# A change to a kernel

A Trainium2 kernel in raw Bass. Each change is traced through the code before it is run; then its result is given, and at the end why.

## The inputs

From the reference program:

~~~python
kernel_name = 'mk_seq_preln_d2_jaxref_r8_6e454f'
~~~

The reference program's inputs, by name, type and shape:

~~~text
L0_attn_x: float32 [8, 512, 128]
L0_attn_Wq: float32 [128, 128]
L0_attn_bq: float32 [128]
L0_attn_Wk: float32 [128, 128]
L0_attn_bk: float32 [128]
L0_attn_Wv: float32 [128, 128]
L0_attn_bv: float32 [128]
L0_attn_Wo: float32 [128, 128]
L0_attn_bo: float32 [128]
L0_attn_W1: float32 [128, 512]
L0_attn_b1: float32 [512]
L0_attn_W2: float32 [512, 128]
L0_attn_b2: float32 [128]
L0_attn_g1: float32 [128]
L0_attn_beta1: float32 [128]
L0_attn_g2: float32 [128]
L0_attn_beta2: float32 [128]
L0_ffn_Wr: float32 [128, 16]
L0_ffn_br: float32 [16]
L0_ffn_W1: float32 [16, 128, 512]
L0_ffn_b1: float32 [16, 512]
L0_ffn_W2: float32 [16, 512, 128]
L0_ffn_b2: float32 [16, 128]
L1_attn_w_qkv: float32 [384, 128]
L1_attn_b_qkv: float32 [384]
L1_attn_w1_write: float32 [64, 128]
L1_attn_w2_write: float32 [64, 128]
L1_attn_w1_read: float32 [64, 128]
L1_attn_w2_read: float32 [64, 128]
L1_attn_w_out: float32 [128, 128]
L1_attn_b_out: float32 [128]
L1_attn_decay_logits: float32 [16]
L1_attn_bias_scale: float32 [16]
L1_ffn_router_w: float32 [8, 128]
L1_ffn_w1: float32 [8, 512, 128]
L1_ffn_b1: float32 [8, 512]
L1_ffn_w2: float32 [8, 128, 512]
L1_ffn_b2: float32 [8, 128]
~~~

## The kernel

This version passes the check below. Parts that the changes do not touch are left out, as marked.

~~~python
from contextlib import ExitStack
import numpy as np
import concourse.bass as bass
from concourse import mybir
F32 = mybir.dt.float32
BF16 = mybir.dt.bfloat16
I32 = mybir.dt.int32
ALU = mybir.AluOpType
ACT = mybir.ActivationFunctionType
AX_X = mybir.AxisListType.X
P = 128
D = 128
B, S = 8, 512
T = S // P
H = 16
HD = D // H
QUAD = 4
F = 512
# ... lines 19 to 26 left out
CH = 2
CAP = TOK
ROW = D + 1
KR0 = STACK + 2
def sem(signal):
    return signal[0]
def per_turn(signal):
    return signal[1]
def turn(signal, i, n):
    return signal[0], i * signal[1] + (n + signal[2])
# ... lines 37 to 51 left out
def build(nc, ins, out):
    ctx = ExitStack()
    with ctx:
        def sb(name, shape, dt=F32):
            return ctx.enter_context(nc.sbuf_tensor(name, shape, dt))
        def dram(name, shape, dt):
            return nc.dram_tensor(name, shape, dt).ap()
        X = sb("X", [P, B * T, D])
# ... lines 60 to 63 left out
        XN = sb("XN", [P, T, D])
        YN = sb("YN", [P, T, D])
        YT = sb("YT", [P, S])
        stat = sb("stat", [P, T, 6])
        mv = sb("mv", [P, T, 2])
        ve = sb("ve", [P, T])
        rstd = sb("rstd", [P, T])
        common = dict(X=X, ident=ident, half=half, eps=eps, pad=pad, XN=XN, YN=YN, YT=YT, stat=stat, mv=mv, ve=ve, rstd=rstd)
# ... lines 72 to 86 left out
def load_inputs(nc, ins, c):
    loaded, made = c["loaded"], c["made"]
    with nc.Block() as block:
        @block.sync
        def _(sp):
            sp.dma_start(c["X"][:, :, :], ins["x"].rearrange("(n p) d -> p n d", p=P)).then_inc(loaded, 16)
# ... lines 93 to 103 left out
def norm_signals(sig, per):
    return {"stats": sig("norm_stats", T * per), "mean": sig("norm_mean", T * per),
            "eps_added": sig("norm_eps_added", per), "rstd": sig("norm_rstd", per), "out": sig("norm_out", T * per)}
def norm_measure(dve, c, norm, i, j, src):
    if j > 0:
        dve.wait_ge(*turn(norm["out"], i, j * T))
    for t in range(T):
        dve.bn_stats(c["stat"][:, t, :], src(t)).then_inc(sem(norm["stats"]), 1)
    dve.wait_ge(*turn(norm["stats"], i, (j + 1) * T))
    dve.memset(c["pad"][:, :], 0.0)
    for t in range(T):
# ... lines 115 to 120 stand in the diff
def norm_scale(dve, c, norm, i, j, dst, src):
    dve.wait_ge(*turn(norm["rstd"], i, j + 1))
# ... lines 123 to 128 stand in the diff
    sp.dma_start(parts_d[:, :, at:at + q1 - q0].rearrange("a p s -> p a s"), src[0:parts_d.shape[1], :, q0:q1]
                 ).then_inc(sem(signal), 16)
def stack_left(sp, stack, parts_d, signal, first):
    _, n, columns = stack.shape
    src = parts_d.rearrange("a (d h) s -> (a d) (h s)", h=H)[:, first * columns:(first + n) * columns]
    sp.dma_start(stack, src.unsqueeze(1).to_broadcast([src.shape[0], PARTS, n * columns])).then_inc(sem(signal), 16)
def stack_right(sp, stack, parts_d, signal, first):
    rows, n, columns = stack.shape
    src = parts_d.rearrange("b (d h) s -> d b (h s)", h=H)[:, :, first * columns:(first + n) * columns]
    for a in range(PARTS):
        at = a * rows // PARTS
        sp.dma_start(stack[at:at + rows // PARTS], src).then_inc(sem(signal), 16)
class Route:
    def __init__(self, nc, ctx, c, tag, E):
        def sb(name, shape, dt=F32):
            return ctx.enter_context(nc.sbuf_tensor(f"{tag}_{name}", shape, dt))
        self.nc, self.tag, self.E, self.first = nc, tag, E, tag == "L0"
        self.x, self.ident, self.eps, self.half = c["X"], c["ident"], c["eps"], c["half"]
# ... lines 147 to 151 left out
        self.mv = sb("rmv", [P, T, 2])
        self.ve = sb("rve", [P, T])
        self.rstd = sb("rrstd", [P, T])
        self.pad = sb("rpad", [P, 1])
        self.XN = sb("XN", [P, T, CH, ROW])
# ... lines 157 to 188 left out
    def signals(self, sig):
# ... lines 190 to 192 left out
        self.turned, self.copied, self.logits = sig("r_turned"), sig("r_copied"), sig("r_logits")
        self.steps, self.exped, self.ranked = sig("r_steps", self.STEPS), sig("r_exped"), sig("r_ranked")
        self.go = sig("r_go")
    def constants(self, pool, made):
        exact = dict(allow_small_or_imprecise_dtypes=True)
# ... lines 198 to 216 left out
    def tile_of(self, i, t):
        return self.x[:, bass.ds(i * T + t, 1), :].rearrange("p a d -> p (a d)")
    def take_stats(self, dve, i):
# ... lines 220 to 223 left out
        for t in range(T):
            dve.bn_aggr(self.mv[:, t, :], self.stat[:, t, :]).then_inc(sem(self.mean), 1)
    def root(self, pool, i):
        pool.wait_ge(*turn(self.mean, i, T))
        pool.tensor_tensor(self.ve[:, :], self.mv[:, :, 1], self.eps[:, :], ALU.add).then_inc(sem(self.eps_added), 1)
        pool.wait_ge(*turn(self.eps_added, i, 1))
        pool.tensor_tensor(self.rstd[:, :], self.ve[:, :], self.half[:, :], ALU.pow).then_inc(sem(self.rooted), 1)
    def scale(self, dve, i, ts, opening=False):
        if ts[0] == 0:
            dve.wait_ge(*turn(self.rooted, i, 1))
            dve.wait_ge(*turn(self.turned, i, 0))
            if not opening:
                dve.wait_ge(*turn((self.put, 16 * CH * T, 0), i, 0))
            dve.tensor_copy(self.XN[:, :, :, D:ROW].rearrange("p t k o -> p t (k o)").bitcast(I32),
                            self.dest[:, bass.ds(i * T, T), :]).then_inc(sem(self.scaled), 1)
        for t in ts:
            dve.tensor_scalar(self.XN[:, t, :, 0:D], over(self.tile_of(i, t), 1, CH), self.mv[:, t, 0:1],
                              self.rstd[:, t:t + 1], ALU.subtract, ALU.mult).then_inc(sem(self.scaled), 1)
    def turn_tokens(self, pe, i, bank):
        for t in range(T):
            last = pe.transpose(bank[:, t * P:(t + 1) * P], self.XN[:, t, 0, 0:D], self.ident[:, :])
        last.then_inc(sem(self.turned), 1)
    def copy_tokens(self, act, i, bank):
        act.wait_ge(*turn(self.turned, i, 1))
# ... lines 248 to 270 left out
    def choose(self, dve, i, part, bank):
# ... lines 272 to 277 left out
        at = bass.ds(i * T, T)
        top = [self.gate[:, k, at] if self.first else red[:, k, :] for k in range(CH)]
        def best(src, k, half):
            if half == 0:
                step(dve.tensor_reduce(top[k], src, AX_X, ALU.max))
                step(dve.tensor_tensor(eq, src, widen(top[k], E), ALU.is_equal))
# ... lines 284 to 334 left out
    def put_rows(self, pool, i):
# ... lines 336 to 338 left out
        for k in range(CH):
            for t in range(T):
                pool.indirect_dma_start(self.x_d, bass.IndirectOffsetOnAxis(self.place_i[:, k, t:t + 1], 0),
                                        self.XN[:, t, k, :], None).then_inc(self.put, 16)
def layer0_attention(nc, ins, c, r, expert_w1, expert_w2):
    with ExitStack() as ctx:
        def sb(name, shape, dt=F32):
            return ctx.enter_context(nc.sbuf_tensor(f"a_{name}", shape, dt))
        signals, flags = [], []
        def sig(name, per=1, start=1):
            signals.append((ctx.enter_context(nc.semaphore(f"a_{name}")), per, start))
            return signals[-1]
# ... lines 351 to 359 left out
        X, XN, YN, YT, ident = c["X"], c["XN"], c["YN"], c["YT"], c["ident"]
# ... lines 361 to 383 left out
        identb = sb("identb", [P, P], BF16)
        PT = w2_rows.rearrange("p (j k s) -> p j k s", k=2, s=S)
        pvs = sb("pvs", [P, S])
        rec = sb("rec", [P, T, QUAD])
        AT = sb("AT", [P, T, D])
        ATT = sb("ATT", [P, S])
        XB = sb("XB", [P, B * T, D])
        XA = sb("XA", [P, T, D])
        XC = sb("XC", [P, T, D])
        ZN = sb("ZN", [P, T, D])
        ZT = sb("ZT", [P, S])
# ... lines 395 to 400 stand in the diff
        PC = ctx.enter_context(nc.psum_tensor("a_PC", [P, S], F32))
        ST = ctx.enter_context(nc.psum_tensor("a_ST", [P, 2, S], F32))
        PV = ctx.enter_context(nc.psum_tensor("a_PV", [P, S], F32))
# ... lines 404 to 409 stand in the diff
        filled, maxed = sig("filled", LOGITS), sig("maxed", LOGITS, 3)
        at_turned, attT = sig("at_turned"), sig("attT")
        wo, resid = sig("wo"), sig("resid")
        z_turned, zT = sig("z_turned"), sig("zT")
        hidden, relu = sig("hidden", FC), sig("relu", FC)
        ffn, summed_up = sig("ffn"), sig("summed_up")
        summed, high, rest, mid, low = (sig(name, 2) for name in ("summed", "high", "rest", "mid", "low"))
        q_stored, k_stored = sig("q_stored", 16), sig("k_stored", 16)
        stacked = [sig(f"stacked{g}", 16 * (1 + PARTS)) for g in range(NQ)]
        mhigh, mlow, mturned, mset = sig("mhigh", NQ), sig("mlow", NQ), sig("mturned", NQ), sig("mset", NQ)
        mstacked = sig("mstacked", 32 * NQ, 33)
# ... lines 421 to 424 left out
        biased, biased2, added = sig("biased"), sig("biased2"), sig("added")
        r.signals(sig)
        r_made, blanked, cleared = flag("r_made"), flag("blanked"), flag("cleared")
        EARLY = {26: [("turned", 0)], 27: [("projected", 0)], 28: [("projected", 1)], 31: [("projected", 2)]}
# ... lines 429 to 435 left out
        def pieces(u, tail, n1, n2, routed):
            return ([(kind, -2, n) for kind, n in ROUTE.get(u, []) if routed]
                    + [(kind, -1, n) for kind, n in TAIL.get(u, []) if tail]
                    + [(kind, 1, n) for kind, n in LATE.get(u, []) if n1]
                    + [(kind, 2, n) for kind, n in EARLY.get(u, []) if n2])
        readers = {"turned": (yT, lambda n: 1), "projected": (lifted, lambda n: n + 1), "v": (vdone, lambda n: 1),
# ... lines 442 to 445 left out
        def order_of(tail, n1, n2, routed, before):
            uses = [use for u in range(UNITS) for use in pieces(u, tail, n1, n2, routed)]
            return dict(zip(uses, [before] + uses))
        FIRST = [("turned", 1, 0)] + [("projected", 1, n) for n in range(4)] + [("v", 1, 0)]
        SECOND = [use for u in range(UNITS) for use in pieces(u, False, False, True, False)]
        opening = dict(zip(FIRST + SECOND, [None] + FIRST + SECOND))
# ... lines 452 to 462 left out
        closing = dict(zip(LAST, [("ffn", -2, 1)] + LAST))
# ... lines 464 to 477 left out
        def _(sp):
# ... lines 479 to 523 left out
            def run(i, tail, n1, n2, routed, prev):
# ... lines 525 to 550 left out
        def _(pool):
# ... lines 552 to 570 left out
                pool.tensor_tensor(part[:, z, 2, :], rot[:, z, 1, :], part[:, z, 1, :], ALU.subtract
                                   ).then_inc(sem(low), 1)
            def bias_tokens(i):
                norm_wait(pool, norm, i, 0)
                pool.tensor_tensor(XB[:, bass.ds(i * T, T), :], XN[:, :, :], over(bo[:, :], 1, T), ALU.add
                                   ).then_inc(sem(biased), 1)
            def bias_more(i):
                pool.wait_ge(*turn(resid, i, 1))
                pool.wait_ge(*turn(added, i, 0))
                pool.tensor_tensor(XC[:, :, :], XA[:, :, :], over(b2[:, :], 1, T), ALU.add).then_inc(sem(biased2), 1)
            def add_up(i):
                pool.wait_ge(*turn(summed_up, i, 1))
# ... lines 583 to 597 stand in the diff
                    rest_of(i + 1, 0)
                    spin(i + 1, 1)
                    low_of(i + 1, 0)
                    rest_of(i + 1, 1)
# ... lines 602 to 612 stand in the diff
                    add_up(i - 1)
                if n2:
                    spin(i + 2, 0)
                if tail:
# ... lines 617 to 622 stand in the diff
            r.root(pool, B - 1)
            r.put_rows(pool, B - 1)
            pool.wait_ge(*turn(added, B, 0))
        @block.scalar
        def _(act):
            act.wait_ge(weights, block_weights)
            def evacuate(use, i):
                kind, batch, n = use
                b = i + batch
                if kind == "turned":
                    act.wait_ge(*turn(turned, b, 1))
                    act.wait_ge(*turn(valued, b, 0))
                    act.activation(YT[:, :], PC[:, :], ACT.Identity, scale=cols[:, 4:5], bias=cols[:, 5:6]
                                   ).then_inc(sem(yT), 1)
                elif kind == "projected":
                    act.wait_ge(*turn(projected, b, n + 1))
                    act.wait_ge(*turn(low, b, 0))
                    act.activation(rot[:, n // 2, n % 2, :], PC[:, :], ACT.Identity, bias=cols[:, n:n + 1]
                                   ).then_inc(sem(lifted), 1)
                elif kind == "at":
                    act.wait_ge(*turn(at_turned, b, 1))
                    act.activation(ATT[:, :], PC[:, :], ACT.Copy).then_inc(sem(attT), 1)
                elif kind == "r_turned":
                    r.copy_tokens(act, b, PC)
                elif kind == "z":
                    act.wait_ge(*turn(z_turned, b, 1))
                    act.activation(ZT[:, :], PC[:, :], ACT.Identity, scale=cols[:, 6:7], bias=cols[:, 7:8]
                                   ).then_inc(sem(zT), 1)
                elif kind == "hidden":
# ... lines 652 to 657 stand in the diff
                act.activation(part[:, z, 0, :], rot[:, z, 0, :], ACT.Copy).then_inc(sem(high), 1)
            def middle_part(z, b):
                act.wait_ge(*turn(rest, b, z + 1))
                act.activation(part[:, z, 1, :], rot[:, z, 1, :], ACT.Copy).then_inc(sem(mid), 1)
            def minus_max(i, g):
                act.wait_ge(*turn(mturned, i, g + 1))
                act.wait_ge(*turn(mstacked, i, 32 * (g - 1)))
                act.activation(less[:, g % 2, :], TB[0:2 * QUAD, :], ACT.Copy).then_inc(sem(mset), 1)
            def copy_values(i, g):
                act.wait_ge(*turn(pv, i, 2 * g + 2))
                act.wait_ge(*turn(pvturned, i, g))
# ... lines 669 to 683 left out
            def run(i, tail, n1, n2, routed, prev):
                for g in range(NQ):
                    for j in range(UQ):
                        u = UQ * g + j
                        for kk in range(2):
                            act.wait_ge(*turn(scored, i, 2 * u + kk + 1))
                            act.wait_ge(*turn(pv, i, 2 * g - 1 + j // QUAD))
                            act.activation(PT[:, j, kk, :], ST[:, kk, :], ACT.Exp).then_inc(sem(exped), 1)
                        if j == 5 and has_quad(g, 1, n1):
                            minus_max(*next_quad(i, g))
                        for use in pieces(u, tail, n1, n2, routed):
                            evacuate(use, i)
                        if routed and u == 6:
# ... lines 697 to 702 stand in the diff
                            middle_part(LATE_MIDS[u], i + 1)
                        if j == 2:
                            if g:
                                copy_values(i, g - 1)
                            elif tail:
                                copy_values(i - 1, NQ - 1)
                            if g == 0:
                                place_values(i)
            act.wait_ge(cleared, 16)
# ... lines 712 to 717 stand in the diff
        @block.vector
        def _(dve):
            dve.memset(V[:, :, :, :], 0.0).then_inc(vmade, 1)
            dve.tensor_copy(identb[:, :], ident[:, :]).then_inc(vmade, 1)
            dve.wait_ge(vmade, 2)
            dve.memset(V[:, :, :, HD:HD + 1], 1.0).then_inc(vmade, 1)
            dve.wait_ge(weights, block_weights)
            dve.wait_ge(vmade, 3)
            dve.wait_ge(r_made, r.MADE)
            def tile_of(rows, i, t):
                return rows[:, bass.ds(i * T + t, 1), :].rearrange("p a d -> p (a d)")
# ... lines 729 to 734 stand in the diff
                    dve.wait_ge(*turn(turned, i, 0))
                    norm_scale(dve, c, norm, i, j, lambda t: YN[:, t, :], lambda t: XN[:, t, :])
                else:
                    dve.wait_ge(*turn(biased, i, 0))
                    norm_scale(dve, c, norm, i, j, lambda t: XN[:, t, :], x_tile(i))
                    norm_wait(dve, norm, i, 0)
            def values(i):
                dve.wait_ge(*turn(valued, i, 1))
                dve.wait_ge(*turn(vplaced, i, 0))
                dve.tensor_tensor(fresh[:, :, :], PC[:, :].rearrange("p (t d) -> p t d", d=D), over(bv[:, :], 1, T),
                                  ALU.add).then_inc(sem(vdone), 1)
            def residual(i):
                dve.wait_ge(*turn(wo, i, 1))
                dve.wait_ge(*turn(biased, i, 1))
                dve.wait_ge(*turn(biased2, i, 0))
                dve.tensor_tensor(XA[:, :, :], PC[:, :].rearrange("p (t d) -> p t d", d=D),
# ... lines 751 to 760 stand in the diff
                dve.tensor_tensor(XC[:, :, :], PC[:, :].rearrange("p (t d) -> p t d", d=D),
                                  XC[:, :, :], ALU.add).then_inc(sem(summed_up), 1)
            def route_measure(i):
                dve.wait_ge(*turn(added, i, 1))
                dve.memset(r.pad[:, :], 0.0)
                r.take_stats(dve, i)
            def maximum(i, n):
                h, t = n // T, n % T
                dve.wait_ge(*turn(filled, i, n + 1))
                dve.tensor_reduce(M[:, t, h:h + 1], FB[n % BANKS][:, :], AX_X, ALU.max).then_inc(sem(maxed), 1)
            def part_max(i, g):
# ... lines 772 to 786 left out
            for i in range(2):
                for j in range(2):
                    measure(i, j)
                    scale(i, j)
# ... lines 791 to 797 left out
            def run(i, tail, n1, n2, routed, prev):
                for g in range(NQ):
                    for j in range(UQ):
                        u = UQ * g + j
                        if j == 4:
                            if g:
                                attend(i, g - 1)
                            elif tail:
                                attend(i - 1, NQ - 1)
                        if ahead(i, g, j, n1):
                            b, ns = ahead(i, g, j, n1)
                            for n in ns:
                                maximum(b, n)
                        if j == 3 and has_quad(g, 1, n1):
                            part_max(*next_quad(i, g))
                        if n1 and u == 12:
                            values(i + 1)
                        if tail and u == 8:
# ... lines 816 to 823 stand in the diff
                            r.choose(dve, i - 2, CHOICES[u], PC)
                        if tail and u == 29:
                            route_measure(i - 1)
                        if tail and u == 31:
                            r.scale(dve, i - 1, range(0, 2), opening=not routed)
                        if routed and u == 1:
# ... lines 830 to 841 stand in the diff
            r.choose(dve, B - 2, "a", PC)
            residual(B - 1)
# ... lines 844 to 850 stand in the diff
            route_measure(B - 1)
            r.scale(dve, B - 1, range(0, T))
            for part_of in "abcdefgh":
                r.choose(dve, B - 1, part_of, PC)
        @block.tensor
        def _(pe):
            pe.wait_ge(weights, block_weights)
            pe.wait_ge(vmade, 3)
            pe.wait_ge(r_made, r.MADE)
            def front(prev, use, i):
                if prev[use]:
                    kind, batch, n = prev[use]
                    pe.wait_ge(*turn(readers[kind][0], i + batch, readers[kind][1](n)))
            def piece(use, i, prev):
                kind, batch, n = use
                b = i + batch
                if kind == "turned":
                    norm_wait(pe, norm, b, 1)
                    front(prev, use, i)
                    for t in range(T):
                        last = pe.transpose(PC[:, t * P:(t + 1) * P], YN[:, t, :], ident[:, :])
                    last.then_inc(sem(turned), 1)
# ... lines 873 to 908 left out
                elif kind == "z":
                    norm_wait(pe, tail_norm, b, 0)
                    front(prev, use, i)
                    for t in range(T):
                        last = pe.transpose(PC[:, t * P:(t + 1) * P], ZN[:, t, :], ident[:, :])
                    last.then_inc(sem(z_turned), 1)
# ... lines 915 to 977 left out
            def run(i, tail, n1, n2, routed, prev):
                for g in range(NQ):
                    for j in range(UQ):
# ... lines 981 to 984 left out
                        if ahead(i, g, j, n1):
                            b, ns = ahead(i, g, j, n1)
                            for n in ns:
                                logits(b, n)
                        if j in (1, 2):
                            if g:
                                values(i, g - 1, j + 1)
                            elif tail:
# ... lines 993 to 995 left out
                        for use in pieces(u, tail, n1, n2, routed):
                            piece(use, i, prev)
                        if j == 3:
                            if g:
                                turn_values(i, g - 1)
                            elif tail:
# ... lines 1002 to 1014 left out
def layer1_attention(nc, ins, c):
    with ExitStack() as ctx:
        def sb(name, shape, dt=F32):
            return ctx.enter_context(nc.sbuf_tensor(f"c_{name}", shape, dt))
        signals, flags = [], []
        def sig(name, per=1, start=1):
            signals.append((ctx.enter_context(nc.semaphore(f"c_{name}")), per, start))
            return signals[-1]
# ... lines 1023 to 1030 left out
        X, XN, ident = c["X"], c["XN"], c["ident"]
# ... lines 1032 to 1041 left out
        bias = sb("bias", [P, H])
# ... lines 1043 to 1069 left out
        PT = sb("PT", [P, QUAD + 1, 2, S])
# ... lines 1071 to 1074 left out
        LQ = flat[:, 0:6 * LINES].rearrange("p (t n) -> p t n", n=LINES)
        LK = flat[:, 6 * LINES:(6 + T) * LINES].rearrange("p (t n) -> p t n", n=LINES)
# ... lines 1077 to 1079 left out
        ATT, XB = c["YT"], c["YN"]
# ... lines 1081 to 1097 left out
        norm = norm_signals(sig, 1)
        turned, xT = sig("turned"), sig("xT")
# ... lines 1100 to 1120 left out
        at_turned, attT, wo, biased, added = sig("at_turned"), sig("attT"), sig("wo"), sig("biased"), sig("added")
        NW = 10 + 1
        EARLY = {21: [("turned", 0)], 22: [("qk", 0)], 23: [("qk", 1)]}
        EARLY.update({24 + n: [("points", n)] for n in range(8)})
        LATE = {4: [("v", 0)]}
        LATE.update({10 + n: [("line", n)] for n in range(5)})
        TAIL = {1: [("at", 0)], 2: [("wo", 0)]}
        MIDS, LMIDS = {24: 0, 25: 1}, {12 + n: n for n in range(5)}
        def pieces(p, tail, n1, n2):
            return ([(kind, -1, n) for kind, n in TAIL.get(p, []) if tail]
                    + [(kind, 1, n) for kind, n in LATE.get(p, []) if n1]
                    + [(kind, 2, n) for kind, n in EARLY.get(p, []) if n2])
        readers = {"turned": (xT, lambda n: 1), "qk": (projected, lambda n: n + 1), "v": (vdone, lambda n: 1),
                   "points": (points, lambda n: n + 1), "line": (lraw, lambda n: n + 1), "at": (attT, lambda n: 1),
                   "wo": (added, lambda n: 1), "pv": (pvcopied, lambda n: n + 1)}
        def order_of(tail, n1, n2, before):
            uses = []
            for g in range(NQ):
                for s in range(SPOTS):
                    uses += pieces(SPOTS * g + s, tail, n1, n2)
                uses.append(("pv", 0, g))
            return dict(zip(uses, [before] + uses))
        OPEN = ([("turned", 1, 0)] + [("points", 1, n) for n in range(8)] + [("qk", 1, 0), ("qk", 1, 1), ("v", 1, 0)]
# ... lines 1144 to 1146 left out
        opening = dict(zip(OPEN, [None] * len(ROOMS) + OPEN))
        opening.update(zip(NEXT, [OPEN[-1]] + NEXT))
# ... lines 1149 to 1163 left out
        def _(sp):
# ... lines 1165 to 1171 left out
            sp.dma_start(bias[:, :], ins["c_bias"].partition_broadcast(P)).then_inc(weights, 16)
# ... lines 1173 to 1192 left out
            def store_lines(n):
# ... lines 1194 to 1196 left out
                for k, (dst, at, width) in enumerate(PIECES):
                    sp.wait_ge(*turn(lthird, n, k + 1))
                    store_parts_of(sp, dst, part[:, IN[k]], at, 0, width, stored[IN[k]])
# ... lines 1200 to 1233 left out
            def run(i, tail, n1, n2, prev):
# ... lines 1235 to 1263 left out
        def _(pool):
            prime(pool, signals)
            norm_root(pool, c, norm, 0, 0)
# ... lines 1267 to 1291 left out
            def bias_tokens(i):
                pool.wait_ge(*turn(added, i, 0))
                pool.tensor_tensor(XB[:, :, :], X[:, bass.ds(i * T, T), :], over(bo[:, :], 1, T), ALU.add
                                   ).then_inc(sem(biased), 1)
# ... lines 1296 to 1306 left out
            def prep(i, first=False):
                if not first:
                    norm_root(pool, c, norm, i, 0)
# ... lines 1310 to 1330 left out
                for n in range(NEWTON):
                    for k, (dst, a, b, op) in enumerate([(p, y, y, ALU.mult), (p, p, length[:, :, :], ALU.mult),
                                                         (p, p, three_halves[:, :, :], ALU.add), (y, y, p, ALU.mult)]):
                        pool.tensor_tensor(dst, a, b, op).then_inc(sem(newton), 1)
# ... lines 1335 to 1362 left out
        def _(act):
            def start_table():
                act.wait_ge(weights, 16 * NW)
                act.wait_ge(table_made, 1)
                act.activation(dec[:, 2, :], dec[:, 1, :], ACT.Exp, scale=-1.0).then_inc(table_made, 1)
                act.wait_ge(table_made, 2)
                act.activation(dec[:, 2, :], dec[:, 2, :], ACT.Ln, bias=1.0).then_inc(table_made, 1)
                act.wait_ge(table_made, 6)
                act.activation(DQ[:, :, :], expo[:, :, :], ACT.Exp).then_inc(table_made, 1)
            def fill_table(h):
                act.activation(table_of_decays[:, h, :], ramp[:, 0:P], ACT.Exp, scale=dec[:, 3, h:h + 1]).then_inc(table_made, 1)
            def evacuate(use, i, PV=PV):
                kind, batch, n = use
                b = i + batch
                if kind == "turned":
                    act.wait_ge(*turn(turned, b, 1))
                    act.wait_ge(*turn(valued, b, 0))
                    act.activation(XT[:, 1:S + 1], PV[:, :], ACT.Copy).then_inc(sem(xT), 1)
                elif kind == "qk":
                    act.wait_ge(*turn(made_qk, b, n + 1))
                    act.wait_ge(*turn(lrest, b, 0))
                    if n == 0:
                        act.activation(raw[:, 0, :], PV[:, :], ACT.Identity, scale=float(HD) ** -0.5, bias=qcol[:, 0:1]
                                       ).then_inc(sem(projected), 1)
                    else:
                        act.activation(raw[:, 1, :], PV[:, :], ACT.Identity, bias=cols[:, 1:2]).then_inc(sem(projected), 1)
# ... lines 1389 to 1424 left out
            for use in OPEN:
                evacuate(use, -1, bank_of[use])
                if use[0] == "turned":
# ... lines 1428 to 1446 left out
            def run(i, tail, n1, n2, prev):
                def spot(g, s):
                    p = SPOTS * g + s
                    for use in pieces(p, tail, n1, n2):
                        evacuate(use, i)
                    if n2 and p in MIDS:
# ... lines 1453 to 1473 left out
        def _(dve):
            norm_measure(dve, c, norm, 0, 0, lambda t: X[:, t, :])
# ... lines 1476 to 1482 left out
            norm_scale(dve, c, norm, 0, 0, lambda t: XN[:, t, :], lambda t: X[:, t, :])
# ... lines 1484 to 1493 left out
            def x_tile(i, t):
                return X[:, bass.ds(i * T + t, 1), :].rearrange("p a d -> p (a d)")
            def measure(i):
                norm_measure(dve, c, norm, i, 0, lambda t: x_tile(i, t))
            def scale(i):
                dve.wait_ge(*turn(turned, i, 0))
                norm_scale(dve, c, norm, i, 0, lambda t: XN[:, t, :], lambda t: x_tile(i, t))
# ... lines 1501 to 1516 left out
            def decay(i):
                dve.wait_ge(*turn(newton, i, 4 * NEWTON))
                rn = guess[:, :, :].rearrange("p z (t h) -> p z t h", t=T)
                dve.tensor_tensor(rn[:, 0], rn[:, 0], over(bias[:, :], 1, T), ALU.mult).then_inc(sem(root), 1)
# ... lines 1521 to 1540 left out
            def add_tokens(i):
                xb = X[:, bass.ds(i * T, T), :]
                dve.wait_ge(*turn(wo, i, 1))
                dve.wait_ge(*turn(biased, i, 1))
# ... lines 1545 to 1589 left out
            scale(1)
# ... lines 1591 to 1596 left out
            def run(i, tail, n1, n2, prev):
                for g in range(NQ):
                    if g:
                        attend(i, g - 1)
                    elif tail:
                        attend(i - 1, NQ - 1)
                    if g == 2 and n2:
                        measure(i + 2)
                    for j in range(1, QUAD):
# ... lines 1606 to 1608 left out
                        if (g, j) == (0, 1) and tail:
# ... lines 1610 to 1616 left out
                        if (g, j) == (2, 1) and n2:
                            scale(i + 2)
                        if (g, j) == (3, 3) and n2:
# ... lines 1620 to 1630 left out
        def _(pe):
# ... lines 1632 to 1635 left out
            def piece(use, i, prev, PV=PV):
                kind, batch, n = use
                b = i + batch
                if kind == "turned":
                    norm_wait(pe, norm, b, 0)
                    front(prev, use, i)
                    for t in range(T):
                        last = pe.transpose(PV[:, t * P:(t + 1) * P], XN[:, t, :], ident[:, :])
                    last.then_inc(sem(turned), 1)
# ... lines 1645 to 1668 left out
                elif kind == "line":
                    src, tiles = [(line[:, 0], range(T)), (line[:, 1], range(T)), (LK, range(T)), (LQ, range(T)),
# ... lines 1671 to 1676 left out
                    for k, t in enumerate(tiles):
                        last = pe.transpose(PV[0:LINES, k * P:(k + 1) * P], src[:, t, :], ident[:, :])
# ... lines 1679 to 1750 left out
            def values(i, g, kt, prev):
# ... lines 1752 to 1758 left out
                for j in range(QUAD):
                    if kt == 0:
                        src = PT[:, j, 0, :]
                    elif kt == 1:
                        src = PT[:, j, 1, 0:3 * P]
                    elif kt == 2:
                        src = PT[:, QUAD, j // 2, (j % 2) * 2 * P:(j % 2 + 1) * 2 * P]
                    else:
                        src = PT[:, j, 1, 3 * P:4 * P]
                    last = pe.matmul(PV[32 * j:32 * j + 32, kt * P:S], V[:, kt, QUAD * g + j, :], src,
# ... lines 1769 to 1777 left out
            for use in OPEN:
                piece(use, -1, opening, bank_of[use])
                if use[0] == "turned":
# ... lines 1781 to 1791 left out
            def run(i, tail, n1, n2, prev):
                def spot(g, s):
                    for use in pieces(SPOTS * g + s, tail, n1, n2):
                        piece(use, i, prev)
                for g in range(NQ):
                    for j in range(QUAD):
# ... lines 1798 to 1800 left out
                        elif j == 0 and tail:
# ... lines 1802 to 1820 left out
def expert_tiles(nc, ins, c, r, W1, W2, out):
    tag, E, first, NT = r.tag, r.E, r.first, r.NT
    func = ACT.Relu if first else ACT.Gelu
    with ExitStack() as ctx:
        def sb(name, shape, dt=F32):
            return ctx.enter_context(nc.sbuf_tensor(f"{tag}_{name}", shape, dt))
# ... lines 1827 to 1833 left out
        GB, WB, YB, MB = 6, 4, len(c[f"{tag}_scattered"]), 4
        assert NT <= P
        X, ident = c["X"], c["ident"]
# ... lines 1837 to 1870 left out
        def _(sp):
            sp.wait_ge(listing, 1)
            sp.wait_ge(r.put, 16 * CH * T * B)
            for n in range(NT):
# ... lines 1875 to 1878 left out
                sp.dma_start(xg[:, n % GB, :], x_d[bass.ds(at, P), :]).then_inc(gathered[n % GB], 16)
# ... lines 1880 to 1888 left out
            def write(i):
                sp.wait_ge(mixed2, T * (i + 1))
                sp.dma_start(rows[:, i * T:(i + 1) * T, :], X[:, i * T:(i + 1) * T, :]).then_inc(written, 16)
# ... lines 1892 to 1901 left out
        def _(pool):
            for n in range(NT):
                pool.wait_ge(di_set, n + 1)
                pool.wait_ge(y_set, n + 1)
                pool.indirect_dma_start(y_d, bass.IndirectOffsetOnAxis(di[:, n % YB:n % YB + 1], 0),
                                        ys[:, n % YB, :], None).then_inc(scattered[n % YB], 16)
        @block.scalar
        def _(act):
            for n in range(NT):
                after(act, y, n - 1)
                for f in range(FC):
# ... lines 1913 to 1916 left out
                    act.activation(hT[:, n % 2, f, :], PS[2 + 2 * (n % 2) + f // 2][:, (f % 2) * P:(f % 2 + 1) * P],
                                   func, bias=W1s[:, n % WB, F + f:F + f + 1]).then_inc(acted, 1)
        @block.vector
        def _(dve):
# ... lines 1921 to 1930 left out
            src, s = 0, 1
            while s < E:
                dst = 2 if src == 1 else 1
                step(dve.tensor_tensor(tiles[:, dst, E:], tiles[:, src, E:], tiles[:, src, E - s:E + E - s], ALU.add))
                src, s = dst, 2 * s
            L = E - 1
            step(dve.tensor_scalar(past[:, 0, 0:L], tiles[:, src, E:E + L], r.column[:, 0:1], None, ALU.is_le))
# ... lines 1938 to 1960 left out
            def set_weights(n):
# ... lines 1962 to 1964 left out
                dve.tensor_scalar(W1s[:, n % WB, :], W1[:, bass.ds(e, 1), :].rearrange("p a f -> p (a f)"), 1.0, None,
# ... lines 1966 to 1994 left out
            for i in range(B):
                dve.wait_ge(y_loaded[i % MB], 16 * CH * (i // MB + 1))
                for k, mixed in enumerate((mixed1, mixed2)):
                    if k:
                        dve.wait_ge(mixed1, T * (i + 1))
                    for t in range(T):
                        n = i * T + t
                        dve.scalar_tensor_tensor(X[:, n, :], got[:, i % MB, k, t, :], r.gate[:, k, n:n + 1], X[:, n, :],
# ... lines 2003 to 2005 left out
        def _(pe):
# ... lines 2007 to 2026 left out
            def second_product(n, e):
                pe.wait_ge(acted, FC * (n + 1))
                after(pe, y_set, n - 1)
                for f in range(FC):
                    last = pe.matmul(PS[6 + n % 2][:, 0:D], hT[:, n % 2, f, :],
                                     W2[:, bass.ds(e, 1), f, :].rearrange("p a d -> p (a d)"),
# ... lines 2033 to 2044 left out
def experts(nc, ins, c, tag, E, out):
    first = tag == "L0"
    func = ACT.Relu if first else ACT.Gelu
    with ExitStack() as ctx:
        def sb(name, shape, dt=F32):
            return ctx.enter_context(nc.sbuf_tensor(f"{tag}_{name}", shape, dt))
# ... lines 2051 to 2059 left out
        CH = 2
        CAP = TOK
        ROW = D + 1
        NT = CH * NG + E - 1
        XB, RB, GB, WB, YB, MB = len(c[f"{tag}_put"]), 2, 6, 4, len(c[f"{tag}_scattered"]), 4
        assert NT <= P
        X, ident = c["X"], c["ident"]
# ... lines 2067 to 2071 left out
        mv = sb("mv", [P, RB, T, 2])
        ve = sb("ve", [P, RB, T])
        rstd = sb("rstd", [P, RB, T])
        XN = sb("XN", [P, XB, T, CH, ROW])
# ... lines 2076 to 2119 left out
        turned, copied, logits = flag("turned"), flag("copied"), flag("logits")
# ... lines 2121 to 2137 left out
        def _(sp):
# ... lines 2139 to 2152 left out
            for n in range(NT):
# ... lines 2154 to 2157 left out
                sp.dma_start(xg[:, n % GB, :], x_d[bass.ds(at, P), :]).then_inc(gathered[n % GB], 16)
# ... lines 2159 to 2167 left out
            def write(i):
                sp.wait_ge(mixed2, T * (i + 1))
                sp.dma_start(rows[:, i * T:(i + 1) * T, :], X[:, i * T:(i + 1) * T, :]).then_inc(written, 16)
# ... lines 2171 to 2180 left out
        def _(pool):
            exact = dict(allow_small_or_imprecise_dtypes=True)
# ... lines 2183 to 2198 left out
            def root(i):
                pool.wait_ge(mean, T * (i + 1))
                after(pool, scaled, T * (i - RB + 1))
                pool.tensor_tensor(ve[:, i % RB, :], mv[:, i % RB, :, 1], c["eps"][:, :], ALU.add).then_inc(eps_added, 1)
                pool.wait_ge(eps_added, i + 1)
                pool.tensor_tensor(rstd[:, i % RB, :], ve[:, i % RB, :], c["half"][:, :], ALU.pow).then_inc(rooted, 1)
            def put_rows(i):
# ... lines 2206 to 2210 left out
                for k in range(CH):
                    for t in range(T):
                        pool.indirect_dma_start(x_d, bass.IndirectOffsetOnAxis(place_i[:, i % XB, k, t:t + 1], 0),
                                                XN[:, i % XB, t, k, :], None).then_inc(put[i % XB], 16)
# ... lines 2215 to 2220 left out
            for n in range(NT):
                pool.wait_ge(di_set, n + 1)
                pool.wait_ge(y_set, n + 1)
                pool.indirect_dma_start(y_d, bass.IndirectOffsetOnAxis(di[:, n % YB:n % YB + 1], 0),
                                        ys[:, n % YB, :], None).then_inc(scattered[n % YB], 16)
        @block.scalar
        def _(act):
            def copy_tokens(i):
                act.wait_ge(turned, i + 1)
# ... lines 2230 to 2242 left out
            for n in range(NT):
                after(act, y, n - 1)
                for f in range(FC):
# ... lines 2246 to 2249 left out
                    act.activation(hT[:, n % 2, f, :], PS[2 + 2 * (n % 2) + f // 2][:, (f % 2) * P:(f % 2 + 1) * P],
                                   func, bias=W1s[:, n % WB, F + f:F + f + 1]).then_inc(acted, 1)
        @block.vector
        def _(dve):
# ... lines 2254 to 2258 left out
            def measure(i):
                after(dve, mean, T * i)
                after(dve, scaled, T * (i - RB + 1))
                for t in range(T):
                    dve.bn_stats(stat[:, t, :], X[:, i * T + t, :]).then_inc(stats, 1)
                dve.wait_ge(stats, T * (i + 1))
                dve.memset(c["pad"][:, :], 0.0)
                for t in range(T):
                    dve.bn_aggr(mv[:, i % RB, t, :], stat[:, t, :]).then_inc(mean, 1)
            def scale(i):
                dve.wait_ge(rooted, i + 1)
                if i >= XB:
                    dve.wait_ge(turned, i - XB + 1)
                    dve.wait_ge(put[i % XB], 16 * CH * T * (i // XB))
                else:
                    dve.wait_ge(made, 5)
                for t in range(T):
                    dve.tensor_scalar(XN[:, i % XB, t, :, 0:D], over(X[:, i * T + t, :], 1, CH),
                                      mv[:, i % RB, t, 0:1], rstd[:, i % RB, t:t + 1], ALU.subtract, ALU.mult
                                      ).then_inc(scaled, 1)
                dve.tensor_copy(XN[:, i % XB, :, :, D:ROW].rearrange("p t k o -> p t (k o)").bitcast(I32), dest[:, i * T:(i + 1) * T, :]).then_inc(tagged, 1)
            def best(src, most, dst):
                step(dve.tensor_reduce(most, src, AX_X, ALU.max))
                step(dve.tensor_tensor(eq[:, :, :], src, widen(most, E), ALU.is_equal))
                step(dve.tensor_tensor(eq[:, :, :], eq[:, :, :], desc[:, :, :], ALU.mult))
                step(dve.tensor_reduce(red[:, 3, :], eq[:, :, :], AX_X, ALU.max))
                step(dve.tensor_tensor(dst, desc[:, :, :], widen(red[:, 3, :], E), ALU.is_equal))
# ... lines 2286 to 2335 left out
            scale(0)
            for i in range(B):
                if i + 1 < B:
                    scale(i + 1)
# ... lines 2340 to 2347 left out
            src, s = 0, 1
            while s < E:
                dst = 2 if src == 1 else 1
                step(dve.tensor_tensor(tiles[:, dst, E:], tiles[:, src, E:], tiles[:, src, E - s:E + E - s], ALU.add))
                src, s = dst, 2 * s
            L = E - 1
            step(dve.tensor_scalar(past[:, 0, 0:L], tiles[:, src, E:E + L], column[:, 0:1], None, ALU.is_le))
# ... lines 2355 to 2377 left out
            def set_weights(n):
# ... lines 2379 to 2381 left out
                dve.tensor_scalar(W1s[:, n % WB, :], W1[:, bass.ds(e, 1), :].rearrange("p a f -> p (a f)"), 1.0, None,
# ... lines 2383 to 2411 left out
            for i in range(B):
                dve.wait_ge(y_loaded[i % MB], 16 * CH * (i // MB + 1))
                for k, mixed in enumerate((mixed1, mixed2)):
                    if k:
                        dve.wait_ge(mixed1, T * (i + 1))
                    for t in range(T):
                        n = i * T + t
                        dve.scalar_tensor_tensor(X[:, n, :], got[:, i % MB, k, t, :], gate[:, k, n:n + 1], X[:, n, :],
# ... lines 2420 to 2422 left out
        def _(pe):
            pe.wait_ge(wr_loaded, 16)
            def turn_batch(i):
                pe.wait_ge(scaled, T * (i + 1))
                after(pe, copied, i - RB + 1)
                for t in range(T):
                    last = pe.transpose(PS[i % RB][:, t * P:(t + 1) * P], XN[:, i % XB, t, 0, 0:D], ident[:, :])
                last.then_inc(turned, 1)
# ... lines 2431 to 2479 left out
            def second_product(n, e):
                pe.wait_ge(acted, FC * (n + 1))
                after(pe, y_set, n - 1)
                for f in range(FC):
                    last = pe.matmul(PS[6 + n % 2][:, 0:D], hT[:, n % 2, f, :],
                                     W2[:, bass.ds(e, 1), f, :].rearrange("p a d -> p (a d)"),
# ... lines 2486 to 2501 left out
def rotary():
# ... lines 2503 to 2507 left out
    scale = f(1.0) / np.sqrt(f(HD))
    turned = np.arange(D).reshape(H, HD).T.reshape(-1)
    return np.ascontiguousarray(np.stack([cos * scale, sin * scale, cos, sin])[:, turned].astype(f))
def lay_out(v):
    turned = np.arange(D).reshape(H, HD).T.reshape(-1)
    swap = turned ^ 1
# ... lines 2514 to 2517 left out
    for n in "qk":
        g["W" + n] = np.asarray(v["L0_attn_W" + n])[:, turned]
        g[f"W{n}s"] = np.asarray(v["L0_attn_W" + n])[:, swap]
    bq, bk = np.asarray(v["L0_attn_bq"]), np.asarray(v["L0_attn_bk"])
    g["acols"] = np.concatenate([col(bq[turned]), col(bq[swap]), col(bk[turned]), col(bk[swap]), col(v["L0_attn_g1"]),
# ... lines 2523 to 2537 left out
    order = np.concatenate([turned, D + turned, np.arange(2 * D, 3 * D)])
# ... lines 2539 to 2547 left out
    g["c_cols"] = np.stack([bqkv[0:D][turned], bqkv[D:2 * D][turned]], axis=1)
# ... lines 2549 to 2564 left out
~~~

## The check

Each version is built for the chip and then run in the instruction-level simulator with its race detector on. The run must end, and the outputs must be finite and agree with the reference within bounds. A version can fail by a data race, a semaphore race, a deadlock, NaN or inf, wrong values, a read of memory that it has not written, or a refusal by the build. The simulator fills memory that was never written with NaN and refuses most reads of bytes that still belong to an earlier tile. The race detector takes semaphore waits and drains, with what follows from them, as order. Queue order serves between TensorE's matmuls and transposes, except in the row-tile case below; on another engine it does not order a compute instruction's write after an earlier compute instruction's read, whatever the distance. It also counts as data races, when nothing orders them, two engines on one PSUM bank and 32-partition quadrant, reads included; two matmuls from different row tiles of one tiling mode into one bank and quadrant; and two Pool instructions in which different Q7 cores both read or both write the same 16 partitions, the cores being counted from each operand's start partition. A wait on an engine's compute instruction covers its earlier compute instructions. Most reads of SBUF or PSUM bytes last written under another tensor's name are refused, padding included.

## Change 1, to the kernel above

~~~diff
--- before.py
+++ after.py
@@ -115,6 +115,7 @@
         dve.bn_aggr(c["mv"][:, t, :], c["stat"][:, t, :]).then_inc(sem(norm["mean"]), 1)
 def norm_root(pool, c, norm, i, j):
     pool.wait_ge(*turn(norm["mean"], i, (j + 1) * T))
+    pool.wait_ge(*turn(norm["out"], i, j * T))
     pool.tensor_tensor(c["ve"][:, :], c["mv"][:, :, 1], c["eps"][:, :], ALU.add).then_inc(sem(norm["eps_added"]), 1)
     pool.wait_ge(*turn(norm["eps_added"], i, j + 1))
     pool.tensor_tensor(c["rstd"][:, :], c["ve"][:, :], c["half"][:, :], ALU.pow).then_inc(sem(norm["rstd"]), 1)
@@ -123,6 +124,16 @@
     for t in range(T):
         dve.tensor_scalar(dst(t), src(t), c["mv"][:, t, 0:1], c["rstd"][:, t:t + 1],
                           ALU.subtract, ALU.mult).then_inc(sem(norm["out"]), 1)
+def norm_shift(pool, c, norm, i, j):
+    pool.tensor_scalar(c["ns"][:, :], c["mv"][:, :, 0], -1.0, None, ALU.mult).then_inc(sem(norm["negated"]), 1)
+    pool.wait_ge(*turn(norm["negated"], i, j + 1))
+    pool.wait_ge(*turn(norm["rstd"], i, j + 1))
+    pool.tensor_tensor(c["ns"][:, :], c["ns"][:, :], c["rstd"][:, :], ALU.mult).then_inc(sem(norm["shift"]), 1)
+def norm_apply(act, c, norm, i, j, dst, src):
+    act.wait_ge(*turn(norm["shift"], i, j + 1))
+    for t in range(T):
+        act.activation(dst(t), src(t), ACT.Identity, scale=c["rstd"][:, t:t + 1], bias=c["ns"][:, t:t + 1]
+                       ).then_inc(sem(norm["out"]), 1)
 def norm_wait(eng, norm, i, j):
     eng.wait_ge(*turn(norm["out"], i, (j + 1) * T))
 def store_parts_of(sp, parts_d, src, at, q0, q1, signal):
@@ -395,6 +406,7 @@
         hT = sb("hT", [P, FC, S])
         tail_c = {name: sb(f"t{name}", list(c[name].shape)) for name in ("stat", "mv", "ve", "rstd", "pad")}
         tail_c["eps"], tail_c["half"] = c["eps"], c["half"]
+        tail_c["ns"] = sb("tns", [P, T])
         q_d = nc.dram_tensor("a_q", [PARTS, P, S], BF16).ap()
         k_d = nc.dram_tensor("a_k", [PARTS, P, S], BF16).ap()
         FB = [ctx.enter_context(nc.psum_tensor(f"a_F{n}", [P, S], F32)) for n in range(BANKS)]
@@ -404,6 +416,9 @@
         TB = ctx.enter_context(nc.psum_tensor("a_TB", [P, S], F32))
         weights, const, vmade = flag("weights"), flag("const"), flag("vmade")
         norm, tail_norm = norm_signals(sig, 2), norm_signals(lambda name, per: sig("t" + name, per), 1)
+        norm.update(negated=sig("norm_negated", 2), shift=sig("norm_shift", 2))
+        tail_norm.update(negated=sig("tnorm_negated"), shift=sig("tnorm_shift"))
+        c = dict(c, ns=sb("ns", [P, T]))
         turned, yT = sig("turned"), sig("yT")
         projected, lifted, spun = sig("projected", 4), sig("lifted", 4), sig("spun", 4)
         valued, vdone, vplaced = sig("valued"), sig("vdone"), sig("vplaced")
@@ -583,15 +598,19 @@
                 xb = X[:, bass.ds(i * T, T), :]
                 pool.tensor_tensor(xb, xb, XC[:, :, :], ALU.add).then_inc(sem(added), 1)
             norm_root(pool, c, norm, 0, 0)
+            norm_shift(pool, c, norm, 0, 0)
             bias_tokens(0)
             norm_root(pool, c, norm, 0, 1)
+            norm_shift(pool, c, norm, 0, 1)
             for z in range(2):
                 spin(0, z)
                 rest_of(0, z)
                 low_of(0, z)
             norm_root(pool, c, norm, 1, 0)
+            norm_shift(pool, c, norm, 1, 0)
             bias_tokens(1)
             norm_root(pool, c, norm, 1, 1)
+            norm_shift(pool, c, norm, 1, 1)
             spin(1, 0)
             def run(i, tail, n1, n2, routed, prev):
                 if n1:
@@ -602,11 +621,14 @@
                     low_of(i + 1, 1)
                 if tail:
                     norm_root(pool, tail_c, tail_norm, i - 1, 0)
+                    norm_shift(pool, tail_c, tail_norm, i - 1, 0)
                     bias_more(i - 1)
                 if n2:
                     norm_root(pool, c, norm, i + 2, 0)
+                    norm_shift(pool, c, norm, i + 2, 0)
                     bias_tokens(i + 2)
                     norm_root(pool, c, norm, i + 2, 1)
+                    norm_shift(pool, c, norm, i + 2, 1)
                 if routed:
                     r.put_rows(pool, i - 2)
                 if tail:
@@ -617,6 +639,7 @@
                     r.root(pool, i - 1)
             turns(pool, run)
             norm_root(pool, tail_c, tail_norm, B - 1, 0)
+            norm_shift(pool, tail_c, tail_norm, B - 1, 0)
             bias_more(B - 1)
             r.put_rows(pool, B - 2)
             add_up(B - 1)
@@ -652,6 +675,17 @@
                     act.wait_ge(*turn(hidden, b, n + 1))
                     act.wait_ge(*turn(ffn, b, 0))
                     act.activation(hT[:, n, :], PC[:, :], ACT.Relu, bias=b1c[:, n:n + 1]).then_inc(sem(relu), 1)
+            def tail_scale(i):
+                act.wait_ge(*turn(z_turned, i, 0))
+                norm_apply(act, tail_c, tail_norm, i, 0, lambda t: ZN[:, t, :], lambda t: XA[:, t, :])
+            def scale(i, j):
+                if j:
+                    act.wait_ge(*turn(turned, i, 0))
+                    norm_apply(act, c, norm, i, j, lambda t: YN[:, t, :], lambda t: XN[:, t, :])
+                else:
+                    act.wait_ge(*turn(biased, i, 0))
+                    norm_apply(act, c, norm, i, j, lambda t: XN[:, t, :],
+                               lambda t: X[:, bass.ds(i * T + t, 1), :].rearrange("p a d -> p (a d)"))
             def high_part(z, b):
                 act.wait_ge(*turn(summed, b, z + 1))
                 act.wait_ge(*turn((q_stored, k_stored)[z], b, 0))
@@ -697,6 +731,12 @@
                             r.exponentials(act, i - 2)
                         if n2 and u in HIGHS:
                             high_part(HIGHS[u], i + 2)
+                        if tail and u == 11:
+                            tail_scale(i - 1)
+                        if n2 and u == 18:
+                            scale(i + 2, 0)
+                        if n2 and u == 23:
+                            scale(i + 2, 1)
                         if n1 and u in LATE_HIGHS:
                             high_part(LATE_HIGHS[u], i + 1)
                         if n1 and u in LATE_MIDS:
@@ -712,6 +752,8 @@
             turns(act, run)
             copy_values(B - 1, NQ - 1)
             for use in LAST:
+                if use[0] == "z":
+                    tail_scale(B - 1)
                 evacuate(use, B)
                 if use[0] == "r_logits":
                     r.exponentials(act, B + use[1])
@@ -729,6 +771,7 @@
             def x_tile(i):
                 return lambda t: tile_of(X, i, t)
             def measure(i, j):
+                dve.wait_ge(*turn(norm["shift"], i, j))
                 norm_measure(dve, c, norm, i, j, (lambda t: XN[:, t, :]) if j else x_tile(i))
             def scale(i, j):
                 if j:
@@ -751,10 +794,8 @@
                                   XB[:, bass.ds(i * T, T), :], ALU.add).then_inc(sem(resid), 1)
             def tail_measure(i):
                 dve.wait_ge(*turn(resid, i, 1))
+                dve.wait_ge(*turn(tail_norm["shift"], i, 0))
                 norm_measure(dve, tail_c, tail_norm, i, 0, lambda t: XA[:, t, :])
-            def tail_scale(i):
-                dve.wait_ge(*turn(z_turned, i, 0))
-                norm_scale(dve, tail_c, tail_norm, i, 0, lambda t: ZN[:, t, :], lambda t: XA[:, t, :])
             def sum_up(i):
                 dve.wait_ge(*turn(ffn, i, 1))
                 dve.wait_ge(*turn(biased2, i, 1))
@@ -816,8 +857,6 @@
                             residual(i - 1)
                         if tail and u == 9:
                             tail_measure(i - 1)
-                        if tail and u == 10:
-                            tail_scale(i - 1)
                         if tail and u == 24:
                             sum_up(i - 1)
                         if routed and u in CHOICES:
@@ -830,12 +869,8 @@
                             r.scale(dve, i - 2, range(2, T))
                         if n2 and u == 16:
                             measure(i + 2, 0)
-                        if n2 and u == 18:
-                            scale(i + 2, 0)
                         if n2 and u == 21:
                             measure(i + 2, 1)
-                        if n2 and u == 23:
-                            scale(i + 2, 1)
             turns(dve, run)
             r.scale(dve, B - 2, range(2, T))
             attend(B - 1, NQ - 1)
@@ -844,7 +879,6 @@
             tail_measure(B - 1)
             for part_of in "bcd":
                 r.choose(dve, B - 2, part_of, PC)
-            tail_scale(B - 1)
             for part_of in "efgh":
                 r.choose(dve, B - 2, part_of, PC)
             sum_up(B - 1)
~~~

### Trace

1. Hunks in order.
 - `norm_root` gains a wait on `norm["out"]`; layer 1 calls it too.
 - New `norm_shift` (Pool, writes `ns`) and `norm_apply` (ScalarE, reads `rstd`, `ns`; increments `out`).
 - New SBUF `tns` and `ns`, both [P, 4] fp32; four semaphores: `negated`, `shift`, and the tail pair.
 - Pool: a `norm_shift` after every layer-0 `norm_root`.
 - ScalarE: `tail_scale` and `scale` defined; called at u 11, 18, 23 and before `z` in LAST.
 - VectorE: `measure` and `tail_measure` gain a `shift` wait; `tail_scale` and the steady `scale` calls leave. The opening `for i in range(2)` loop keeps its VectorE `scale`.

2. Counts. `turn` gives `i*per + n + start`. For `norm["out"]` per is 8 and start 1. `norm_root(0,0)` waits out >= 1, (0,1) >= 5, (1,0) >= 9, (2,0) >= 17, (7,1) >= 61. The increments total 1+4, 1+8, and so on, so each wait equals exactly the earlier outputs. `shift` has per 2: `measure(0,0)` waits 1, (0,1) waits 2, (2,0) waits 5; the pool adds one per call, so four calls after priming give 5. Tail: out per 4, shift per 1; `tail_measure(0)` waits 1, `tail_measure(7)` waits 8. The new signals go through `sig`, so they enter `signals` before the pool block runs. The body of `prime` and its layer-0 call are left out; layer 1's printed `prime(pool, signals)` stands ahead of its first root.

3. `ns` on Pool. The negation writes `ns` and reads the means; the root before it waited `mean`. The product waits `negated` and `rstd`, so both same-engine reads after writes have semaphores. Could the next negation overwrite `ns` while the earlier product or ScalarE still uses it? The next root waits `out(i, j*T)`, covering the ScalarE readers. In the opening, ScalarE reads nothing, and VectorE's `norm_scale` does not wait `shift`; but `measure` waits `shift` before producing `mean`, and the root waits that `mean`. The product is ordered either way. All Pool operands start at partition 0, so the Q7 split is identical. `ve` and `rstd` rewrites fall under the same two chains.

4. `mv` and `stat`. `bn_aggr` for (i,j) overwrites means that Pool's negation reads. `dve.wait_ge(*turn(norm["shift"], i, j))` covers it: for (2,1) it needs 6, reached after `norm_shift(2,0)`. It also covers VectorE's own earlier `bn_aggr` reads of `stat` and the `pad` memset, since shift follows root follows mean. ScalarE never reads `mv`. The tail has the same wait.

5. `XN`, `YN` on ScalarE.
 - `scale(2,0)` writes `XN`. Readers before it: Pool `bias_tokens(1)`, covered by `biased(i,0)`; VectorE `bn_stats` of (1,1), covered because shift(2,0) follows mean(2,0); the opening's VectorE `norm_scale(1,1)`, covered by root (2,0) waiting out 17.
 - In a middle trip, `scale(5,0)` writes `XN` after ScalarE itself read it in `scale(4,1)`. Queue order does not order that. The chain is `scale(4,1)` -> out 41 -> `norm_root(5,0)` -> shift -> `norm_apply` wait. The added line in `norm_root` supplies it.
 - `scale(i,1)` reads `XN` written by ScalarE: root (i,1) waits `out(i,4)`. Covered.
 - `YN` is read by the transposes; `act.wait_ge(*turn(turned, i, 0))` covers them.
 - VectorE `measure(i,1)` reads the ScalarE-written `XN`; `norm_measure` waits `out(i, 4)` for j > 0.

6. Is `out` a semaphore race now that two engines increment it? VectorE brings it to 17. ScalarE's first increment follows shift(2,0), which follows Pool's wait for 17. The two streams do not overlap. The tail `out` has only ScalarE.

7. `X`. ScalarE reads rows of batch i+2; the writer is `add_up` of that batch. It waits `summed_up`, which descends through TensorE from `turned`, whose piece waits `out(b, 8)`. Ordered.

8. `XA`, `ZN`. The removed VectorE `tail_scale` read `XA` on the engine that next rewrites it in `residual(i+1)`. Now a ScalarE read must end first. `residual` waits `wo(i+1,1)`; TensorE issued that after its `z` piece for batch i, which holds `norm_wait(pe, tail_norm, b, 0)`. That waits the ScalarE outputs, and through shift and mean also `bn_stats` of `XA`. Pool's read is under `biased2`. `ZN` is rewritten only after `z_turned(i,0)`. The waits that left VectorE (`z_turned`, tail `rstd`, `biased`, `turned`, `rstd`, `norm_wait`) guard the moved accesses in the printed code; the two `rstd` waits also ordered the next `bn_aggr` write of `mv` after Pool's read, which the `shift` waits of step 4 now cover; `sum_up` has its own `ffn` and `biased2`.

9. Deadlock at u 18 and u 23. ScalarE at u 18 waits shift(i+2,0): Pool root needs VectorE `measure` at u 16. VectorE up to u 16 needs `attend(i,0)` at u 12, fed by `copy_values` at ScalarE u 10, and maxima from TensorE around u 16. ScalarE has finished its exps through 18. `copy_values(i,1)` stands after `scale` inside u 18; its user `attend(i,1)` is at VectorE u 20, past the measurement. At u 23, `measure(i+2,1)` at u 21 needs `attend(i,1)`, `copy_values` of u 18, and out from ScalarE 18: all earlier. TensorE's `turned` piece is at u 26. Pool between these has only `bias_tokens(i+2)`. No cycle in printed lines.

10. Deadlock at u 11. ScalarE waits tail shift(i-1). VectorE measures at u 9 after `residual` at u 8. Pool reaches the tail root only after `low_of(i+1, 1)`, which needs ScalarE's late high and mid parts. `LATE_MIDS` stands in left-out lines; an entry at u >= 11 would close a cycle. `TAIL` is left out too: a `z` evacuation at u <= 11 precedes `tail_scale` in the queue and would hang. Nothing printed gives either. Old `tail_scale` was at VectorE u 10, so `z` at 12 or later fits the design, but this stays open.

11. Closing. ScalarE calls `tail_scale(B-1)` before evacuating `z`. VectorE does `choose(B-2,"a")`, `residual`, `tail_measure` before the other choices; Pool does root and shift straight after `turns`. None waits for what ScalarE does after `z` in those printed lines, though the body of `choose` is partly hidden.

12. Layer 1. `norm_root(i)` waits out 4i+1. `mean(i)` is produced after `scale(i-1)` in VectorE order, and that scale needs only older work, so the wait is met. At i=0 it is 1, the priming.

13. Legality and values. `tensor_scalar` with `None` second scalar is the form already used, here on Pool over SBUF. `activation` takes [P,1] scale and bias; the Trainium skill's ScalarE page states that it computes func(scale*in+bias), with one fused rounding. x*rstd - mean*rstd equals (x-mean)*rstd up to fp32 rounding. The growth is 32 bytes per partition; the total cannot be formed. `c = dict(c, ...)` is local and rebinds a parameter, and `tail_c` gets its own `ns`, so every name exists and is written before its first read.

14. Weighing. No printed line shows a race. The riskiest new access is ScalarE rewriting `XN` after its own read; `pool.wait_ge(*turn(norm["out"], i, j * T))` closes it through shift. The remaining doubt is a hang at u 11 resting on hidden tables. The forecast is that the version passes.

Verdict before the run: it passes the check (chance of passing: 73 in 100).

### Result

The version passed the check. It also gave the right result on a Trainium2 chip.

## Why change 1 passed

A near version failed with a data race:

~~~text
RaceCondition: Single-core race (core 0)
WRITE(mv) without proper synchronization with prior op READ(mv) which is Pool instruction #28, but this WRITE is only synchronized with Pool instructions through #27.
Prior Instruction I-619 :  PL TensorScalarPtr out=[dt.float32@a_ns_set:[[4, 128], [1, 4]]] in=[dt.float32@mv_set:[[8, 128], [2, 4]], -1] op0=AluOpType.mult reverse0=False op1=AluOpType.bypass reverse1=False apply_transpose=False is_tensor_scalar_addr=False is_scalar_tensor_tensor=False is_tensor_tensor_scan=False negate_second_output=False  update:S[a_norm_negated]++1
[cut]
~~~

From that version to this one:

~~~diff
--- before.py
+++ after.py
@@ -772,4 +772,5 @@
                 return lambda t: tile_of(X, i, t)
             def measure(i, j):
+                dve.wait_ge(*turn(norm["shift"], i, j))
                 norm_measure(dve, c, norm, i, j, (lambda t: XN[:, t, :]) if j else x_tile(i))
             def scale(i, j):
@@ -794,4 +795,5 @@
             def tail_measure(i):
                 dve.wait_ge(*turn(resid, i, 1))
+                dve.wait_ge(*turn(tail_norm["shift"], i, 0))
                 norm_measure(dve, tail_c, tail_norm, i, 0, lambda t: XA[:, t, :])
             def sum_up(i):
~~~

The risky addition is a new Pool reader of `mv`. `norm_shift` negates `c["mv"][:, :, 0]` in the Pool instruction right after the one with which `norm_root` writes `rstd`. In the opening, VectorE's `norm_scale` waits only for `norm["rstd"]`, so finishing it says nothing about the negation. The next `measure` then rewrites `mv` with `bn_aggr`.

The near version lacked the two `shift` waits. Its message names the Pool `TensorScalarPtr` that reads `mv_set` and writes `a_ns_set`, instruction #28, and says the VectorE write was ordered only through #27. That fits a wait on `rstd`, the instruction just before the negation. The writer is not printed; likely it is a `bn_aggr` of `measure(0, 1)`.

Here `dve.wait_ge(*turn(norm["shift"], i, j))` asks for 2 at (0, 1): one from the start and one from `norm_shift(0, 0)`. The product that raises `shift` waits for `negated`, so the negation is complete. `tail_measure` has the same guard for `tail_c["mv"]`; the tail without it was not reported by any run.

Another new hazard is ScalarE rewriting `XN` after reading it in `scale(i, 1)`. `norm_root`'s wait on `norm["out"]` orders it, through `shift`. So does ScalarE's own wait on `turned` when it evacuates that batch at u 26, because TensorE's `turned` piece first does `norm_wait(pe, norm, b, 1)`. Before the change, VectorE was the last user of `mv`, and its `rstd` wait covered Pool's only read. The rule, that a wait on an engine's compute instruction covers it and its earlier compute instructions but no later one, comes from the check's text and the message.

The trace in hindsight. The forecast was right. Step 4 decided it: it names the negation as the reader that `bn_aggr` could overwrite and quotes the `shift` wait that closes it, exactly what the near version lacked. Step 5 closes the ScalarE reuse of `XN` with the right value, 1 + 5 × 8 = 41. Step 5, and step 14 after it, give the added `norm_root` line too much credit: the `turned` evacuation at u 26 already orders `scale(4,1)` before `scale(5,0)`. The conclusion that `XN` is safe stands. Step 10 left a possible hang at u 11 open, resting on `LATE_MIDS` and `TAIL`, which are left out; the pass settles that no such hang occurs. Step 9 rested on the unprinted value of `UQ` and on a guess about when the maxima arrive, step 11 on the partly hidden body of `choose`, and step 13 on a space total that cannot be formed; the pass settles these too.

To carry over. When a helper adds a second read of a shared statistics buffer after the instruction whose semaphore the writer already follows, check that the next rewrite waits for a signal raised after that added read.
